# A change to a kernel

A Trainium2 kernel in raw Bass. Each change is traced through the code before it is run; then its result is given, and at the end why.

## The inputs

From the reference program:

~~~python
kernel_name = 'mk_adj_preln_d1_adj_r2_99bdff'
_drawn_inputs = setup_inputs
def setup_inputs(seed: int=0):
    np.random.seed(seed)
    _w = jnp.asarray
    def _rec_inputs():
        import jax
        import jax.numpy as jnp
        _gk = jax.random.key(seed)
        x = 7.22e-05 + 1 * jax.random.normal(jax.random.fold_in(_gk, 1), (16, 512, 512), jnp.float32)
        _a = jax.random.bernoulli(jax.random.fold_in(_gk, 2), 0.00390625, (16, 512, 512))
        _a = jnp.logical_or(_a, jnp.swapaxes(_a, -1, -2))
        _a = jnp.logical_or(_a, jnp.eye(512, dtype=bool))
        adj = _a.astype(jnp.int32)
        return (x, adj)
    x, adj = _rec_inputs()
    def _L0_gnn_setup():
        import jax, jax.numpy as jnp
        import numpy as np
        import math
        D_MODEL = 512
        N_HEADS = 16
        D_HEAD = D_MODEL // N_HEADS
        B, S = (4, 1024)
        key = jax.random.key(seed)
        ks = jax.random.split(key, 10)
        x = jax.random.normal(ks[0], (B, S, D_MODEL), dtype=jnp.float32)
        mask = jax.random.randint(ks[1], (B, S, S), 0, 2, dtype=jnp.int32)
        eye = jnp.eye(S, dtype=jnp.int32)[None]
        mask = jnp.maximum(mask, eye)
        std = 1.0 / math.sqrt(D_MODEL)
        Wq = jax.random.normal(ks[2], (D_MODEL, D_MODEL), dtype=jnp.float32) * std
        Wk = jax.random.normal(ks[3], (D_MODEL, D_MODEL), dtype=jnp.float32) * std
        Wv = jax.random.normal(ks[4], (D_MODEL, D_MODEL), dtype=jnp.float32) * std
        Wo = jax.random.normal(ks[5], (D_MODEL, D_MODEL), dtype=jnp.float32) * std
        bq = jnp.zeros((D_MODEL,), dtype=jnp.float32)
        bk = jnp.zeros((D_MODEL,), dtype=jnp.float32)
        bv = jnp.zeros((D_MODEL,), dtype=jnp.float32)
        bo = jnp.zeros((D_MODEL,), dtype=jnp.float32)
        return {'x': x, 'mask': mask, 'Wq': Wq, 'bq': bq, 'Wk': Wk, 'bk': bk, 'Wv': Wv, 'bv': bv, 'Wo': Wo, 'bo': bo}
    _L0_gnn_all = _L0_gnn_setup()
    _L0_gnn_in = {k: v for k, v in _L0_gnn_all.items() if k in ('Wq', 'bq', 'Wk', 'bk', 'Wv', 'bv', 'Wo', 'bo')}
    del _L0_gnn_all
    return {'x': x, 'adj': adj, 'L0_gnn_Wq': _L0_gnn_in['Wq'], 'L0_gnn_bq': _L0_gnn_in['bq'], 'L0_gnn_Wk': _L0_gnn_in['Wk'], 'L0_gnn_bk': _L0_gnn_in['bk'], 'L0_gnn_Wv': _L0_gnn_in['Wv'], 'L0_gnn_bv': _L0_gnn_in['bv'], 'L0_gnn_Wo': _L0_gnn_in['Wo'], 'L0_gnn_bo': _L0_gnn_in['bo']}
def setup_inputs(seed=0):
    import zlib
    import numpy as np
    out = dict(_drawn_inputs(seed))
    spreads = {'L0_gnn_bq': (0.0, 0.645),
     'L0_gnn_bk': (0.0, 0.8),
     'L0_gnn_bv': (0.0, 0.1),
     'L0_gnn_bo': (0.0, 0.1)}
    factors = {}
    for name, (base, spread) in spreads.items():
        noise = np.random.default_rng([zlib.crc32(name.encode()), seed]).standard_normal(out[name].shape)
        drawn = base * np.exp(spread * noise) if base else spread * noise
        out[name] = jnp.asarray(drawn.astype(out[name].dtype))
    for name, factor in factors.items():
        out[name] = (out[name] * factor).astype(out[name].dtype)
    return out
~~~

## The kernel

This version passes the check below. Parts that the changes do not touch are left out, as marked.

~~~python
from contextlib import ExitStack
import concourse.bass as bass
from concourse import mybir
ALU = mybir.AluOpType
ACT = mybir.ActivationFunctionType
F32 = mybir.dt.float32
F32R = mybir.dt.float32r
BF16 = mybir.dt.bfloat16
I32 = mybir.dt.int32
P = 128
HEADS = 16
GROUP = 4
NT = 4
SLOTS = 64
S1_AT, S2_AT = 35, 60
ADJ_AT = (17, 24, 30, 36)
FIRST_BIAS_AT = (26, 27, 28, 30)
FIRST_STATS_AT, FIRST_NORM_AT = (18, 20, 22, 24), (20, 22, 24, 26)
BIAS_AT = (24, 30, 36, 46)
STATS_AT, RSTD_AT, NORM_AT = (26, 35, 46, 55), (28, 37, 47, 56), (30, 43, 50, 60)
MASKED = -2.0 ** 100
LN_EPS = 1e-5
STACK = 96
P_RING = 10
PV_AT = {6: (0, 1), 14: (2, 3), 22: (4, 5), 30: (6, 7), 38: (8, 9), 46: (10, 11), 50: (12,), 58: (13, 14), 62: (15,)}
ON_GPSIMD, LAST_ON_GPSIMD = (4, 5, 6, 12, 13, 14, 15), (4, 12)
TILES = ([("o", t) for t in range(4)]
         + [("q", 0), ("k", 0), ("v", 0), ("q", 1), ("k", 1), ("v", 1), ("q", 2), ("k", 2),
            ("v", 2), ("q", 3), ("v", 3), ("k", 3)])
QKV_TILES = [x for x in TILES if x[0] != "o"]
QK_ORDER = [x for x in TILES if x[0] in "qk"]
TURNS = {1: [("h", 0, 0)], 5: [("h", 1, 0)], 8: [("c", 1, -1)], 10: [("h", 2, 0)], 13: [("h", 3, 0)],
         24: [("c", 2, -1)], 40: [("c", 3, -1)], 56: [("c", 0, 0)]}
RING = []
# ... lines 35 to 37 left out
LAST_OUT_AT = {20: (0, 0), 24: (0, 1), 37: (0, 2), 38: (0, 3), 39: (1, 0), 40: (1, 1), 41: (1, 2), 42: (1, 3), 50: (2, 0),
               52: (2, 1), 54: (2, 2), 56: (2, 3)}
O_HI_AT = {16: 0, 31: 1, 47: 2, 63: 3}
O_LO_AT = {17: 0, 32: 1, 48: 2, 63: 3}
C_AT = {4: (1, -1), 20: (2, -1), 36: (3, -1), 52: (0, 0)}
def attention_block(nc, x, adj, Wq, bq, Wk, bk, Wv, bv, Wo, bo, out):
    B, S, D = x.shape
    DH = D // HEADS
    SCALE = float(DH) ** -0.5
# ... lines 47 to 50 left out
    with ExitStack() as ctx:
        def sb(name, shape, dt):
            return ctx.enter_context(nc.sbuf_tensor(name, shape, dt))
        def sem(name):
            return ctx.enter_context(nc.semaphore(name))
# ... lines 56 to 67 left out
        adj_tile = turned[:, 2:4, :].rearrange("p a s -> p (a s)").bitcast(I32)
        bias_q = sb("bias_q", [P, NT, S], BF16)
        keep_k = sb("keep_k", [P, NT // 2, S], I32)
        probs = sb("probs", [P, P_RING, S], F32)
        part_hi = sb("part_hi", [P, S], F32R)
        part_lo = sb("part_lo", [P, S], F32R)
        y_tile = sb("y_tile", [P, 2, D], F32)
        cols = sb("cols", [P, 3 * NT + 1], F32)
        bq_col, bk_col, bv_col = (cols[:, NT * i:NT * i + NT] for i in range(3))
        minus_half = cols[:, 3 * NT:3 * NT + 1]
        bo_row = sb("bo_row", [P, D], F32)
        ident = sb("ident", [P, P], F32)
        ident_b = ident[:].bitcast(BF16).rearrange("p (q two) -> p q two", two=2)[:, :, 1]
        stats = sb("stats", [P, 6], F32)
        mean_var = sb("mean_var", [P, 2, 2], F32)
        rstd = sb("rstd", [P, 2, 1], F32)
        neg_max = sb("neg_max", [P, 2, 16], F32)
        exp_sum = sb("exp_sum", [P, 16], F32)
        c_all = sb("c_all", [P, 16], F32)
        c_parts = sb("c_parts", [P, 2, 16], F32R)
        c_rows = sb("c_rows", [32, P], F32R)
        ps1 = ctx.enter_context(nc.psum_tensor("ps1", [P, 3, S], F32))
        ps2 = ctx.enter_context(nc.psum_tensor("ps2", [P, 2, S], F32))
        psP = ctx.enter_context(nc.psum_tensor("psP", [P, 2, S], F32))
        psO = ctx.enter_context(nc.psum_tensor("psO", [P, S], F32))
        w_in = {n: [sem(f"w{n}_in{h}") for h in range(2)] for n in "qkvo"}
        cols_in, cols_turned, cols_done = sem("cols_in"), sem("cols_turned"), sem("cols_done")
        bo_in, ones_done = sem("bo_in"), sem("ones_done")
        w_hi_done = {n: sem(f"w{n}_hi_done") for n in "qkvo"}
        w_lo_done = {n: [sem(f"w{n}_lo_done{h}") for h in range(2)] for n in "qkvo"}
        ones_set = sem("ones_set")
        last_y_in = [sem("last_y_in2"), sem("last_y_in3")]
        ident_done = sem("ident_done")
        x_in = [sem(f"x_in{t}") for t in range(NT)]
        adj_in, first_adj_in = sem("adj_in"), [sem(f"first_adj_in{t}") for t in range(NT)]
        y_in = [sem("y_in0"), sem("y_in1")]
        y_out = [sem("y_out0"), sem("y_out1")]
        stack_in = {"q": sem("q_stack_in"), "k": sem("k_stack_in")}
        first_stack_in = {n: [sem(f"first_{n}_stack_in{g}") for g in range(NT)] for n in "qk"}
        c_in = sem("c_in")
        stats_done, aggr_done = sem("stats_done"), sem("aggr_done")
        var_done, rstd_done, norm_done = sem("var_done"), sem("rstd_done"), sem("norm_done")
        h_turned, h_hi_done, h_lo_done = sem("h_turned"), sem("h_hi_done"), sem("h_lo_done")
        bias_done = sem("bias_done")
        m_in, keep_done = [sem("m_in0"), sem("m_in1")], sem("keep_done")
        qkv_done, out_done = sem("qkv_done"), sem("out_done")
        qk_hi_done, qk_lo_done = sem("qk_hi_done"), sem("qk_lo_done")
        v_done = sem("v_done")
        scores1, masked_max, exp1_done = sem("scores1"), sem("masked_max"), sem("exp1_done")
        ln_done, c_sum_done, c_hi_done, c_lo_done = sem("ln_done"), sem("c_sum_done"), sem("c_hi_done"), sem("c_lo_done")
        c_turned, c_rows_done = sem("c_turned"), sem("c_rows_done")
        scores2, exp2_done = sem("scores2"), sem("exp2_done")
        vector_masked, gpsimd_masked = sem("vector_masked"), sem("gpsimd_masked")
        pv_done, o_hi_done, o_lo_done = sem("pv_done"), sem("o_hi_done"), sem("o_lo_done")
        y_plus_bo, y_done = sem("y_plus_bo"), sem("y_done")
        w_staged = {"q": probs[:, 0:4, :], "k": probs[:, 4:8, :], "v": v_sb[:, 2:6, :], "o": probs[:, 0:4, :]}
        LAST = B - 1
        last_turn_bank = (B * len(RING) + RING.index(("c", 3, -1))) % 3
        last_out = [psP[:, 0, :], psP[:, 1, :]] + [ps1[:, i, :] for i in range(3) if i != last_turn_bank]
        def x_view(b, t):
            return x_tile[:, t, :]
        def x_landed(b, t):
            return x_in[t], 16 * (b + 1)
        def adj_view(b, t):
            if b == 0 and t > 0:
                return keep_k[:, t - 1, :] if t < 3 else y_tile[:, 0, :].bitcast(I32)
            return adj_tile
        def adj_landed(b, t):
            return (adj_in, 16 * (4 * b + t - 3)) if b else (first_adj_in[t], 16)
        def y_view(b, t):
            return x_tile[:, t, :] if b == LAST and t >= 2 else y_tile[:, t % 2, :]
        def turns(k, u):
            if k == 0:
                return [x for x in TURNS.get(u, ()) if x[0] != "h"] + ([("h", u // 2, 0)] if u in (1, 3, 5, 7) else [])
            return TURNS.get(u, ())
        def stack_loaded(b, kind, g):
            return (stack_in[kind], 192 * (4 * b + g - 3)) if b else (first_stack_in[kind][g], 192)
        def part_of(b, i):
            if b == 0:
                return oT_hi[:, i % 4, :], oT_lo[:, i % 4, :]
            if i in (0, 4):
                return y_tile[:, 0, :].bitcast(F32R), y_tile[:, 1, :].bitcast(F32R)
            if i in (1, 3, 5):
                return (oT_hi[:, 2, :], oT_lo[:, 2, :]) if i == 1 else (oT_hi[:, 3, :], oT_lo[:, 3, :])
            if i in (2, 6):
                return part_hi[:], part_lo[:]
            return v_sb[:, (4 * b + 4) % 6, :].bitcast(F32R), v_sb[:, (4 * b + 5) % 6, :].bitcast(F32R)
        def part_user_before(b, i):
            if b == 0:
                return (0, i - 4) if i >= 4 else None
            if i >= 4 and i < 7:
                return (b, {4: 0, 5: 3, 6: 2}[i])
            if b == 1:
                return (0, 4 + {1: 2, 3: 3}[i]) if i in (1, 3) else None
            return (b - 1, 6) if i == 2 else None
        def products(u):
            at = {0: (0, 4), 1: (4, 8), 3: (8, 12)} if u // 4 * 4 + 2 in PV_AT else {0: (0, 3), 1: (3, 6), 2: (6, 9), 3: (9, 12)}
            return range(*at.get(u % 4, (0, 0)))
        def tile_at(k, T):
            if k == 0:
                return QKV_TILES[T - 2] + (0,) if 2 <= T < 14 else None
            kind, n = TILES[T]
            b = k - 2 if kind == "o" else k
            return (kind, n, b) if have(b) and (kind != "o" or b != LAST) else None
        def qkv_before(b, kind, n):
            return 12 * b + QKV_TILES.index((kind, n))
        def have(b):
            return 0 <= b < B
        def due(count):
            return max(count, 0)
        def pass1(k, u):
            return (k, u - S1_AT) if u >= S1_AT else (k - 1, u + SLOTS - S1_AT)
        def bank1(k, item):
            if k == 0 and item[0] == "h":
                return ps1[:, item[1] % 3, :]
            return ps1[:, (k * len(RING) + RING.index(item)) % 3, :]
        def pass2(k, u):
            return (k, u - S2_AT) if u >= S2_AT else (k - 1, u + SLOTS - S2_AT)
        def on_gpsimd(b, n):
            return n % 16 in (LAST_ON_GPSIMD if b == LAST and n >= 32 else ON_GPSIMD)
        gpsimd_counts = [0]
        for i in range(SLOTS * B):
            gpsimd_counts.append(gpsimd_counts[-1] + on_gpsimd(i // SLOTS, i % SLOTS))
        def gpsimd_before(n):
            return gpsimd_counts[max(n, 0)]
        def vector_before(n):
            return max(n, 0) - gpsimd_counts[max(n, 0)]
        def load_stack(queue, b, i, pieces=("hi0", "lo", "hi1"), heads=range(GROUP)):
            if not have(b):
                return
            kind, g = QK_ORDER[i]
            stack = q_stack if kind == "q" else k_stack
            lo_row = 64 if kind == "q" else 32
            hi_rows = [r for r in (0, 32, 64) if r != lo_row]
            queue.wait_ge(scores2, due(64 * (b - 1) + 16 * (g + 1)))
            for piece in pieces:
                if piece == "lo":
                    queue.wait_ge(qk_lo_done, due(8 * b + i + 1))
                    row, part = lo_row, part_of(b, i)[1]
                else:
                    queue.wait_ge(qk_hi_done, due(8 * b + i + 1))
                    row, part = hi_rows[int(piece[2])], part_of(b, i)[0]
                for j in heads:
                    queue.dma_start(stack[row:row + 32, g, j, :].bitcast(F32),
                                    part[32 * j:32 * j + 32, :].bitcast(F32)).then_inc(stack_loaded(b, kind, g)[0], 16)
        def halves(b, g):
            return [slice(0, S // 2), slice(S // 2, S)] if (b, g) == (LAST, NT - 1) else [slice(0, S)]
        def blocks(step, first):
            for k in range(first, B + 2):
                step(k, k % 2)
        block = ctx.enter_context(nc.Block())
        @block.sync
        def _(sp):
            def load_x(b, t):
                if have(b):
                    row = 4 * b + t
                    sp.wait_ge(h_turned, due(4 * (b - 1) + t + 1))
                    sp.dma_start(x_view(b, t), x_rows[bass.ds(row, 1)].rearrange("a p d -> (a p) d")
                                 ).then_inc(x_landed(b, t)[0], 16)
            def load_adj(b, t):
                if have(b):
                    row = 4 * b + t
                    if b > 0:
                        sp.wait_ge(bias_done, 4 * b + t)
                        sp.wait_ge(keep_done, 2 * b)
                    sp.dma_start(adj_view(b, t), adj_rows[bass.ds(row, 1)].rearrange("a p d -> (a p) d")
                                 ).then_inc(adj_landed(b, t)[0], 16)
            def turn_mask(b, half):
                if have(b):
                    sp.wait_ge(bias_done, 4 * b + 4)
                    sp.wait_ge(keep_done, due(2 * b - 1 + half))
                    sp.wait_ge(vector_masked, due(vector_before(64 * (b - 1) + 48 + 8 * half + 4)))
                    for t in range(NT):
                        sp.dma_start_transpose(turned[:, half::2, P * t:P * t + P],
                                               bias_q[:, t, 2 * P * half:2 * P * half + 2 * P]).then_inc(m_in[half], 16)
            def load_y(b, t):
                if have(b):
                    row = 4 * b + t
                    if b == LAST and t >= 2:
                        sp.wait_ge(h_turned, 4 * B)
                    else:
                        sp.wait_ge(y_out[t % 2], due(16 * (2 * b + t // 2)))
                    sp.dma_start(y_view(b, t), x_rows[bass.ds(row, 1)].rearrange("a p d -> (a p) d")
                                 ).then_inc(last_y_in[t - 2] if b == LAST and t >= 2 else y_in[t % 2], 16)
            def store_y(b, t):
                if have(b):
                    row = 4 * b + t
                    sp.wait_ge(y_done, due(4 * b + t + 1))
                    sp.dma_start(out_rows[bass.ds(row, 1)].rearrange("a p d -> (a p) d"), y_view(b, t)
                                 ).then_inc(y_out[t % 2], 16)
            def load_weight(n, w):
                if n == "o":
                    sp.wait_ge(w_lo_done["q"][0], 1)
                    sp.wait_ge(w_lo_done["q"][1], 1)
                for h in range(2):
                    sp.dma_start(w_staged[n][:, 2 * h:2 * h + 2, :], w.rearrange("(t p) d -> p t d", p=P)[:, 2 * h:2 * h + 2, :]
                                 ).then_inc(w_in[n][h], 16)
            def load_ones(g):
                sp.wait_ge(ones_set, 1)
                sp.dma_start(k_stack[STACK:STACK + 2, g].bitcast(F32), oT_hi[0:2].bitcast(F32)).then_inc(ones_done, 16)
            def step(k, parity):
                for u in range(SLOTS):
                    if u in (12, 14, 16, 18) and k > 0: load_x(k + 1, (u - 12) // 2)
                    if k == 0 and u == 27: load_weight("o", Wo)
                    if k == 0 and u == 47:
                        sp.dma_start(bo_row[:], bo.rearrange("(a d) -> a d", a=1).to_broadcast([P, D])).then_inc(bo_in, 16)
                    if u in ADJ_AT and k: load_adj(k, ADJ_AT.index(u))
                    if u < 20 and u % 4 == 1 and u >= 5: store_y(k - 2, (u - 5) // 4)
                    if u in (7, 11) and k - 2 != LAST: load_y(k - 2, (u + 1) // 4)
                    if u in ((44, 46) if k - 1 == LAST else (56, 57)):
                        if have(k):
                            sp.wait_ge(*stack_loaded(k, "q", 2))
                        load_y(k - 1, u % 2 if have(k) else (u - 44) // 2)
                    if u in (48, 50) and k - 1 == LAST: load_y(LAST, (u - 44) // 2)
                    if u == (49 if k else 35): turn_mask(k, 0)
                    if u == (58 if k else 36): turn_mask(k, 1)
                    if u in (8, 10, 12) and k > 1 and have(k - 1):
                        load_stack(sp, k - 1, 7, (("hi0",), ("lo",), ("hi1",))[(u - 8) // 2])
                    if u % 4 == 1 and u > 1:
                        done = tile_at(k, u // 4 - 1)
                        if done == ("k", 0, 0):
                            load_stack(sp, 0, 1, ("lo",))
                        elif done in (("q", 2, 0), ("k", 2, 0)):
                            load_stack(sp, 0, QK_ORDER.index(done[:2]), ("lo", "hi1"))
                        elif done and done[0] in "qk" and (done[:2] != ("q", 3) or k == 0):
                            load_stack(sp, done[2], QK_ORDER.index(done[:2]))
                    if u == 59 and k > 0 and have(k):
                        load_stack(sp, k, 6)
            for t in range(NT):
                load_x(0, t)
            load_weight("q", Wq)
            load_weight("k", Wk)
            for g in range(NT):
                load_ones(g)
            load_weight("v", Wv)
            for t in range(NT):
                load_x(1, t)
            for t in range(NT):
                load_adj(0, t)
            blocks(step, first=0)
            for s in y_out:
                sp.wait_ge(s, 16 * 2 * B)
        @block.gpsimd
        def _(pool):
            nc.gpsimd.memset(ident[:], 0.0).then_inc(ident_done, 1)
            nc.gpsimd.memset(minus_half, -0.5).then_inc(ident_done, 1)
            pool.wait_ge(ident_done, 2)
            nc.gpsimd.affine_select(out=ident[:], in_=ident[:], compare_op=ALU.not_equal, fill=1.0, base=0,
                                    pattern=[[-1, P]], channel_multiplier=1).then_inc(ident_done, 1)
            def form_rstd(b, t):
                if have(b):
                    pool.wait_ge(aggr_done, due(4 * b + t + 1))
                    nc.gpsimd.tensor_scalar(mean_var[:, t % 2, 1:2], mean_var[:, t % 2, 1:2], LN_EPS, None, ALU.add
                                            ).then_inc(var_done, 1)
                    pool.wait_ge(var_done, due(4 * b + t + 1))
                    nc.gpsimd.tensor_tensor(rstd[:, t % 2, :], mean_var[:, t % 2, 1:2], minus_half, ALU.pow
                                            ).then_inc(rstd_done, 1)
            def add_bo(b, t):
                if have(b):
                    if b == LAST:
                        pool.wait_ge(c_lo_done, 4 * B)
                    if b == LAST and t >= 2:
                        pool.wait_ge(last_y_in[t - 2], 16)
                    else:
                        pool.wait_ge(y_in[t % 2], due(16 * (2 * b + t // 2 + 1)))
                    nc.gpsimd.tensor_tensor(y_view(b, t), y_view(b, t), bo_row[:], ALU.add
                                            ).then_inc(y_plus_bo, 1)
            def split_lo(n):
                for h in range(2):
                    pool.wait_ge(w_hi_done[n], h + 1)
                    part = slice(2 * h, 2 * h + 2)
                    nc.gpsimd.tensor_tensor(w_lo[n][:, part, :], w_staged[n][:, part, :], w_hi[n][:, part, :].bitcast(F32), ALU.subtract
                                            ).then_inc(w_lo_done[n][h], 1)
            def mask(b, n):
                kt = n % 16 // 4
                if n < 16 and n % 4 == 0:
                    pool.wait_ge(keep_done, due(2 * b + kt // 2 + 1))
                pool.wait_ge(exp2_done, due(64 * b + n + 1))
                bits = probs[:, (SLOTS * b + n) % P_RING, :].bitcast(I32)
                nc.gpsimd.tensor_tensor(bits, bits, keep_k[:, kt // 2, :], ALU.mult).then_inc(gpsimd_masked, 1)
            def form_keep(b, half):
                if have(b):
                    pool.wait_ge(m_in[half], 64 * (b + 1))
                    pool.wait_ge(vector_masked, due(vector_before(64 * (b - 1) + 48 + 8 * half + 8)))
                    pool.wait_ge(gpsimd_masked, due(gpsimd_before(64 * (b - 1) + 48 + 8 * half + 8)))
                    nc.gpsimd.tensor_scalar(keep_k[:, half, :], turned[:, 2 + half, :], -1.0 / MASKED, 1.0, ALU.mult, ALU.add
                                            ).then_inc(keep_done, 1)
            def step(k, parity):
                for u in range(SLOTS):
                    if u in (55, 62): form_keep(k, (u - 55) // 7)
                    if k == 0 and u == 8: split_lo("q")
                    if k == 0 and u == 49: split_lo("o")
                    at = RSTD_AT if k else FIRST_STATS_AT
                    if u in at: form_rstd(k + 1, at.index(u))
                    if k == 1 and u == 61: pool.wait_ge(bo_in, 16)
                    b, n = pass2(k, u)
                    if have(b) and on_gpsimd(b, n):
                        mask(b, n)
                    if u == 10 and k - 2 != LAST: add_bo(k - 2, 2)
                    if u == 15 and k - 2 != LAST: add_bo(k - 2, 3)
                    if u == (46 if k - 1 == LAST else 61): add_bo(k - 1, 0)
                    if u == (54 if k - 1 == LAST else 63): add_bo(k - 1, 1)
                    if u in (54, 55) and k - 1 == LAST: add_bo(LAST, u - 52)
            pool.wait_ge(ident_done, 3)
            nc.gpsimd.memset(oT_hi[0:2].bitcast(F32), 1.0).then_inc(ones_set, 1)
            pool.wait_ge(ones_set, 1)
            for t in range(NT):
                form_rstd(0, t)
            pool.wait_ge(rstd_done, 4)
            blocks(step, first=0)
        @block.scalar
        def _(act):
            def wait_stack_loaded(k, i):
                kind, n = QK_ORDER[i]
                act.wait_ge(*stack_loaded(k, kind, n))
            def load_c(b, g):
                if have(b):
                    act.wait_ge(c_rows_done, due(4 * b + g + 1))
                    for part in range(2):
                        act.dma_start(q_stack[STACK + part:STACK + part + 1, g, :, :].rearrange("a j (t q) -> a (j t) q", q=P).bitcast(F32),
                                      c_rows[16 * part:16 * part + 16, :].bitcast(F32)).then_inc(c_in, 16)
            nc.scalar.preload_act_table_set("natural_log_exp_and_others")
            for i, vector in enumerate((bq, bk, bv)):
                act.dma_start(c_rows[NT * i:NT * i + NT, :].bitcast(F32), vector.rearrange("(t p) -> t p", p=P)).then_inc(cols_in, 16)
            def split_weight(n, h):
                act.wait_ge(w_in[n][h], 16)
                part = slice(2 * h, 2 * h + 2)
                nc.scalar.activation(w_hi[n][:, part, :], w_staged[n][:, part, :], ACT.Identity).then_inc(w_hi_done[n], 1)
            def step(k, parity):
                for u in range(SLOTS):
                    if k == 0:
                        if u in (4, 8): split_weight("q", u // 8)
                        if u in (9, 10): split_weight("k", u - 9)
                        if u == 11:
                            act.wait_ge(cols_turned, 1)
                            nc.scalar.activation(cols[:, 0:3 * NT], ps2[:, 0, 0:3 * NT], ACT.Identity).then_inc(cols_done, 1)
                            act.wait_ge(cols_done, 1)
                        if u in (12, 14): split_weight("v", u // 14)
                        if u in (48, 50): split_weight("o", (u - 48) // 2)
                        if u == 59:
                            for n in "ko":
                                act.wait_ge(w_lo_done[n][0], 1)
                                act.wait_ge(w_lo_done[n][1], 1)
                    b, n = pass1(k, u - 1) if u else pass1(k - 1, SLOTS - 1)
                    if have(b):
                        g, qt, j = n // 16, n % 16 // 4, n % 4
                        col = 4 * j + qt
                        act.wait_ge(masked_max, due(64 * b + n + 1))
                        if n % 16 == 0:
                            act.wait_ge(ln_done, due(4 * b + g))
                        item = bank1(k if u else k - 1, ("s", (u - 1) % SLOTS))
                        nc.scalar.activation(item, item, ACT.Exp, scale=-1.0,
                                             bias=neg_max[:, g % 2, col:col + 1],
                                             accum_out=exp_sum[:, col:col + 1]).then_inc(exp1_done, 1)
                        if n % 16 == 15:
                            act.wait_ge(exp1_done, due(64 * b + n + 1))
                            act.wait_ge(c_lo_done, due(4 * b + g))
                            nc.scalar.activation(c_all[:], exp_sum[:], ACT.Ln).then_inc(ln_done, 1)
                    if k == 0 and 37 <= u < 45:
                        load_stack(act, 0, 4 + (u - 37) // 4, ("hi0",), [(u - 37) % 4])
                    if u in O_HI_AT and have(k - 1):
                        g = O_HI_AT[u]
                        act.wait_ge(pv_done, due(16 * (k - 1) + 4 * g + 4))
                        if g == 0:
                            act.wait_ge(out_done, due(4 * (k - 1)))
                        if k == 1:
                            wait_stack_loaded(0, 4 + g)
                        if have(k) and g >= 2:
                            wait_stack_loaded(k, {2: 1, 3: 5}[g])
                        for i, half in enumerate(halves(k - 1, g)):
                            act.wait_ge(o_lo_done, due(4 * (k - 1) + g + i))
                            nc.scalar.activation(oT_hi[:, g, half], psO[:, half], ACT.Identity, bias=bv_col[:, g:g + 1]).then_inc(o_hi_done, 1)
                    if u % 4 == 0:
                        T = (u // 4 - 1) % 16
                        kind, n, b = tile_at(k if u else k - 1, T) or (None, None, None)
                        if kind in ("q", "k"):
                            i = QK_ORDER.index((kind, n))
                            act.wait_ge(qkv_done, due(qkv_before(b, kind, n) + 1))
                            if part_user_before(b, i):
                                wait_stack_loaded(*part_user_before(b, i))
                            if b > 0 and i == 0:
                                act.wait_ge(bias_done, 4)
                                act.wait_ge(y_out[0], due(32 * (b - 1)))
                            if b > 0 and i in (1, 3):
                                act.wait_ge(out_done, due(4 * (b - 1)))
                            if b > 0 and i == 7:
                                act.wait_ge(pv_done, 16 * (b - 1) + 15)
                            bias = (bq_col if kind == "q" else bk_col)[:, n:n + 1]
                            if (kind, n, b) == ("q", 0, 0):
                                act.wait_ge(ones_done, 16 * NT)
                            nc.scalar.activation(part_of(b, i)[0], psP[:, T % 2, :], ACT.Identity, bias=bias).then_inc(qk_hi_done, 1)
                            if (kind, n, b) == ("k", 0, 0):
                                load_stack(act, 0, 1, ("hi0", "hi1"))
                        elif kind == "v" and b > 0 and n < 2:
                            act.wait_ge(qkv_done, due(qkv_before(b, kind, n) + 1))
                            act.wait_ge(pv_done, due(16 * (b - 1)))
                            if b > 1:
                                wait_stack_loaded(b - 1, 7)
                            nc.scalar.activation(v_sb[:, (4 * b + n) % 6, :], psP[:, T % 2, :], ACT.Identity).then_inc(v_done, 1)
                    b, n = pass2(k, u)
                    if have(b):
                        if n % 4 == 2:
                            act.wait_ge(pv_done, due(16 * b + (n - 2) // 4 - 1))
                        act.wait_ge(scores2, due(64 * b + n + 1))
                        nc.scalar.activation(probs[:, (SLOTS * b + n) % P_RING, :], ps2[:, n % 2, :], ACT.Exp, scale=SCALE
                                             ).then_inc(exp2_done, 1)
                    for kind, n, rel in turns(k, u - 1):
                        if kind == "c":
                            load_c(k + rel, n)
                    for kind, n, rel in turns(k, u):
                        if kind == "h" and have(k):
                            act.wait_ge(h_turned, due(4 * k + n + 1))
                            if n == 0:
                                act.wait_ge(qkv_done, due(12 * k))
                            nc.scalar.activation(hT_hi[:, :, P * n:P * n + P], bank1(k, (kind, n, rel)).rearrange("p (t q) -> p t q", q=P),
                                                 ACT.Relu).then_inc(h_hi_done, 1)
            blocks(step, first=0)
        @block.vector
        def _(dve):
            def wait_stack_loaded(k, i):
                kind, n = QK_ORDER[i]
                dve.wait_ge(*stack_loaded(k, kind, n))
            def ln_stats(b, t):
                if have(b):
                    dve.wait_ge(*x_landed(b, t))
                    dve.wait_ge(aggr_done, due(4 * b + t))
                    nc.vector.bn_stats(stats[:], x_view(b, t)).then_inc(stats_done, 1)
                    dve.wait_ge(norm_done, due(4 * b + t - 1))
                    dve.wait_ge(stats_done, due(4 * b + t + 1))
                    nc.vector.bn_aggr(mean_var[:, t % 2, :], stats[:]).then_inc(aggr_done, 1)
            def normalise(b, t):
                if have(b):
                    dve.wait_ge(rstd_done, due(4 * b + t + 1))
                    nc.vector.tensor_scalar(x_view(b, t), x_view(b, t), mean_var[:, t % 2, 0:1],
                                            rstd[:, t % 2, :], ALU.subtract, ALU.mult).then_inc(norm_done, 1)
            def form_bias(b, t):
                if have(b):
                    dve.wait_ge(m_in[0], due(64 * b))
                    dve.wait_ge(m_in[1], due(64 * b))
                    dve.wait_ge(masked_max, due(64 * (b - 1) + 48 + 4 * t + 4))
                    dve.wait_ge(*adj_landed(b, t))
                    nc.vector.tensor_scalar(bias_q[:, t, :], adj_view(b, t), 0.0, MASKED, ALU.is_equal, ALU.mult
                                            ).then_inc(bias_done, 1)
            def form_c(b, g):
                dve.wait_ge(ln_done, due(4 * b + g + 1))
                nc.vector.tensor_tensor(c_all[:], neg_max[:, g % 2, :], c_all[:], ALU.subtract).then_inc(c_sum_done, 1)
                dve.wait_ge(c_sum_done, due(4 * b + g + 1))
                dve.wait_ge(c_turned, due(4 * b + g))
                nc.vector.tensor_scalar(c_parts[:, 0, :], c_all[:], 1.0 / SCALE, None, ALU.mult).then_inc(c_hi_done, 1)
                dve.wait_ge(c_hi_done, due(4 * b + g + 1))
                nc.vector.scalar_tensor_tensor(out=c_parts[:, 1, :], in0=c_all[:], scalar=1.0 / SCALE,
                                               in1=c_parts[:, 0, :].bitcast(F32), op0=ALU.mult, op1=ALU.subtract
                                               ).then_inc(c_lo_done, 1)
            def take_turn(k, kind, n, rel):
                b = k + rel
                if not have(b):
                    return
                if kind == "h":
                    dve.wait_ge(h_hi_done, due(4 * b + n + 1))
                    nc.vector.scalar_tensor_tensor(
                        out=hT_lo[:, :, P * n:P * n + P], in0=bank1(k, (kind, n, rel)).rearrange("p (t q) -> p t q", q=P), scalar=0.0,
                        in1=hT_hi[:, :, P * n:P * n + P].bitcast(F32), op0=ALU.max, op1=ALU.subtract
                    ).then_inc(h_lo_done, 1)
                elif kind == "c":
                    dve.wait_ge(c_turned, due(4 * b + n + 1))
                    dve.wait_ge(c_in, due(32 * (4 * b + n)))
                    nc.vector.tensor_copy(c_rows[:], bank1(k, (kind, n, rel))[0:32, 0:P]).then_inc(c_rows_done, 1)
            def split_lo(n, h):
                dve.wait_ge(w_hi_done[n], h + 1)
                part = slice(2 * h, 2 * h + 2)
                nc.vector.tensor_tensor(w_lo[n][:, part, :], w_staged[n][:, part, :], w_hi[n][:, part, :].bitcast(F32), ALU.subtract
                                        ).then_inc(w_lo_done[n][h], 1)
            def step(k, parity):
                for u in range(SLOTS):
                    if k == 0:
                        if u == 3: normalise(0, 3)
                        if u in (9, 10): split_lo("k", u - 9)
                        if u in (14, 15): split_lo("v", u - 14)
                        if u == 12:
                            dve.wait_ge(cols_done, 1)
                    for kind, n, rel in turns(k, u):
                        if kind == "c":
                            take_turn(k, kind, n, rel)
                    b, n = pass1(k, u)
                    if have(b):
                        g, qt, j = n // 16, n % 16 // 4, n % 4
                        col = 4 * j + qt
                        if g == 0 and j == 0:
                            dve.wait_ge(bias_done, due(4 * b + qt + 1))
                        dve.wait_ge(scores1, due(64 * b + n + 1))
                        nc.vector.tensor_tensor_reduce(bank1(k, ("s", u)), bank1(k, ("s", u)), bias_q[:, qt, :], -SCALE, 3.0e38,
                                                       ALU.add, ALU.min, neg_max[:, g % 2, col:col + 1]
                                                       ).then_inc(masked_max, 1)
                    b, n = pass2(k, u - 1) if u else pass2(k - 1, SLOTS - 1)
# ... lines 562 to 593 left out
                    if u % 4 == 1 and u != 17 or u == 18:
                        T = (u // 4 - 1) % 16
                        done = tile_at(k if u >= 4 else k - 1, T)
                        if k - 2 == LAST and T < NT:
                            done = ("o", T, LAST)
                        kind, n, b = done or (None, None, None)
                        if kind == "o":
                            dve.wait_ge(out_done, due(4 * b + n + 1))
# ... lines 602 to 608 left out
                        elif kind in ("q", "k"):
                            i = QK_ORDER.index((kind, n))
                            dve.wait_ge(qk_hi_done, due(8 * b + i + 1))
                            bias = (bq_col if kind == "q" else bk_col)[:, n:n + 1]
# ... lines 613 to 623 left out
                    at = BIAS_AT if k else FIRST_BIAS_AT
                    if u in at: form_bias(k, at.index(u))
                    at = STATS_AT if k else FIRST_STATS_AT
                    if u in at: ln_stats(k + 1, at.index(u))
                    at = NORM_AT if k else FIRST_NORM_AT
                    if u in at: normalise(k + 1, at.index(u))
            ln_stats(0, 0)
            ln_stats(0, 1)
# ... lines 632 to 638 left out
        def _(pe):
            def wait_tile_out(k, T):
                while tile_at(k, T) is None:
                    k, T = (k, T - 2) if T >= 2 else (k - 1, T + 14)
                    if k < 0:
                        return
                kind, n, b = tile_at(k, T)
                if kind == "o":
                    pe.wait_ge(y_done, due(4 * b + n + 1))
                elif kind == "v":
                    pe.wait_ge(v_done, due(4 * b + n + 1))
                else:
                    i = QK_ORDER.index((kind, n))
                    pe.wait_ge(qk_hi_done, due(8 * b + i + 1))
                    pe.wait_ge(qk_lo_done, due(8 * b + i + 1))
            def wait_bank1(k, item):
                if k == 0 and item[0] == "h":
# ... lines 656 to 658 left out
                    return
                at = k * len(RING) + RING.index(item) - 3
                while at >= 0:
                    kb, i = divmod(at, len(RING))
# ... lines 663 to 679 left out
            def three_products(acc, w_h, w_l, m_h, m_l, kt):
                nc.tensor.matmul(acc, w_h, m_h, start=(kt == 0), stop=False)
                nc.tensor.matmul(acc, w_h, m_l, start=False, stop=False)
                return nc.tensor.matmul(acc, w_l, m_h, start=False, stop=(kt == NT - 1))
            def project(k, u):
                T = u // 4
                if tile_at(k, T) is None:
                    return
                for i in products(u):
                    product(k, T, i // 3, i % 3)
            def product(k, T, kt, i):
                kind, n, b = tile_at(k, T)
                if kt == 0 and i == 0:
                    wait_tile_out(*((k, T - 2) if T >= 2 else (k - 1, T + 14)))
# ... lines 694 to 696 left out
                if i == 0 and b == 0 and n == 0 and kt % 2 == 0:
                    pe.wait_ge(w_hi_done[kind], kt // 2 + 1)
                if i == (2 if kind in "qk" else 1) and b == 0 and n == 0 and kt % 2 == 0:
                    pe.wait_ge(w_lo_done[kind][kt // 2], 1)
                if i == 0 and T == 0 and kind == "o":
# ... lines 702 to 704 left out
                rows = slice(P * n, P * n + P)
                if kind in "qk":
                    w_h, w_l, m_h, m_l = w_hi[kind][:, kt, rows], w_lo[kind][:, kt, rows], hT_hi[:, kt, :], hT_lo[:, kt, :]
                elif kind == "v":
# ... lines 709 to 730 left out
            def project_last(g, n):
                half = (g == NT - 1 and n >= 2)
                pe.wait_ge(o_hi_done, 4 * LAST + g + 1 + half)
                pe.wait_ge(o_lo_done, 4 * LAST + g + 1 + half)
                if g == 0 and n < 2:
                    pe.wait_ge(y_done, 4 * LAST - 1 + n)
                elif g == 0:
                    pe.wait_ge(exp1_done, 64 * B)
                rows = slice(P * n, P * n + P)
                last = three_products(last_out[n], oT_hi[:, g, rows], oT_lo[:, g, rows], w_hi["o"][:, g, :], w_lo["o"][:, g, :], g)
                if g == NT - 1:
                    last.then_inc(out_done, 1)
# ... lines 743 to 797 left out
_INS = ['x', 'adj', 'L0_gnn_Wq', 'L0_gnn_bq', 'L0_gnn_Wk', 'L0_gnn_bk', 'L0_gnn_Wv', 'L0_gnn_bv', 'L0_gnn_Wo', 'L0_gnn_bo']
def kernel(**inputs):
# ... lines 800 to 805 left out
    for name in _INS:
        a = _np.ascontiguousarray(inputs[name])
        arrays[f"in_{name}_dram"] = a
        args.append(nc.dram_tensor(f"in_{name}_dram", a.shape, _mybir.dt.from_np(a.dtype), kind="ExternalInput").ap())
    out = nc.dram_tensor("out_0_dram", inputs["x"].shape, _mybir.dt.float32, kind="ExternalOutput").ap()
# ... lines 811 to 814 left out
~~~

## The check

Each version is built for the chip and then run in the instruction-level simulator with its race detector on. The run must end, and the outputs must be finite and agree with the reference within bounds. A version can fail by a data race, a semaphore race, a deadlock, NaN or inf, wrong values, a read of memory that it has not written, or a refusal by the build. The simulator fills memory that was never written with NaN and refuses most reads of bytes that still belong to an earlier tile. The race detector takes semaphore waits and drains, with what follows from them, as order. Queue order serves between TensorE's matmuls and transposes, except in the row-tile case below; on another engine it does not order a compute instruction's write after an earlier compute instruction's read, whatever the distance. It also counts as data races, when nothing orders them, two engines on one PSUM bank and 32-partition quadrant, reads included; two matmuls from different row tiles of one tiling mode into one bank and quadrant; and two Pool instructions in which different Q7 cores both read or both write the same 16 partitions, the cores being counted from each operand's start partition. A wait on an engine's compute instruction covers its earlier compute instructions. Most reads of SBUF or PSUM bytes last written under another tensor's name are refused, padding included.

## Change 1, to the kernel above

~~~diff
--- before.py
+++ after.py
@@ -200,6 +200,8 @@
             lo_row = 64 if kind == "q" else 32
             hi_rows = [r for r in (0, 32, 64) if r != lo_row]
             queue.wait_ge(scores2, due(64 * (b - 1) + 16 * (g + 1)))
+            if b > 0:
+                queue.wait_ge(stack_in[kind], 192 * (4 * b + g - 4))
             for piece in pieces:
                 if piece == "lo":
                     queue.wait_ge(qk_lo_done, due(8 * b + i + 1))
@@ -282,7 +284,7 @@
                     if u == (49 if k else 35): turn_mask(k, 0)
                     if u == (58 if k else 36): turn_mask(k, 1)
                     if u in (8, 10, 12) and k > 1 and have(k - 1):
-                        load_stack(sp, k - 1, 7, (("hi0",), ("lo",), ("hi1",))[(u - 8) // 2])
+                        load_stack(sp, k - 1, 7, ((), ("lo",), ("hi1",))[(u - 8) // 2])
                     if u % 4 == 1 and u > 1:
                         done = tile_at(k, u // 4 - 1)
                         if done == ("k", 0, 0):
@@ -290,9 +292,9 @@
                         elif done in (("q", 2, 0), ("k", 2, 0)):
                             load_stack(sp, 0, QK_ORDER.index(done[:2]), ("lo", "hi1"))
                         elif done and done[0] in "qk" and (done[:2] != ("q", 3) or k == 0):
-                            load_stack(sp, done[2], QK_ORDER.index(done[:2]))
+                            load_stack(sp, done[2], QK_ORDER.index(done[:2]), ("hi0", "lo", "hi1") if k == 0 else ("lo", "hi1"))
                     if u == 59 and k > 0 and have(k):
-                        load_stack(sp, k, 6)
+                        load_stack(sp, k, 6, ("lo", "hi1"))
             for t in range(NT):
                 load_x(0, t)
             load_weight("q", Wq)
@@ -423,6 +425,10 @@
                             act.wait_ge(exp1_done, due(64 * b + n + 1))
                             act.wait_ge(c_lo_done, due(4 * b + g))
                             nc.scalar.activation(c_all[:], exp_sum[:], ACT.Ln).then_inc(ln_done, 1)
+                    b, T = (k, (u - 1) // 4 - 1) if u > 4 else (k - 1, 15)
+                    done = tile_at(b, T) if u > 0 and b > 0 else None
+                    if done and done[0] in "qk":
+                        load_stack(act, done[2], QK_ORDER.index(done[:2]), ("hi0",), [(u - 1) % 4])
                     if k == 0 and 37 <= u < 45:
                         load_stack(act, 0, 4 + (u - 37) // 4, ("hi0",), [(u - 37) % 4])
                     if u in O_HI_AT and have(k - 1):
~~~

### Trace

1. The diff, in order.
 - `load_stack`: for `b > 0` each call also waits `stack_in[kind] >= 192 * (4 * b + g - 4)`.
 - SP, u = 8: the piece list for stack 7 becomes `()`.
 - SP, u % 4 == 1: for k > 0 only `("lo", "hi1")` is issued.
 - SP, u == 59: stack 6 keeps `("lo", "hi1")`.
 - ACT: a new block before the `O_HI_AT` block issues one head of `hi0` per slot, touching `q_stack`/`k_stack`, `part_of(b, i)[0]`, `stack_in`, `scores2` and `qk_hi_done`.

2. Are all 12 DMAs of a stack still issued? For k = 1, q0 is T = 4, so ACT takes heads 0..3 at u = 21..24, and SP gives 8 more: 12 * 16 = 192. T = 15 (k3) falls at u = 1..4 of the next k with b = k - 1. At u = 61..63 T = 14 would reach only three heads, but `TILES[14]` is ("v", 3), which loads nothing. For batch 15, k3 is loaded at k = 16, and at k = 17 `have(16)` is false. Batch 0 keeps its own path. The totals hold.

3. Does the new wait make the shared semaphore ambiguous or circular? For b = 1, g = 0 it is 192 * 0. For q1 it is 192, met only when all of q0 has landed. Stack n + 1 of a kind cannot increment before 192 * n is reached, so the two queues cannot fill each other's count. ACT needs q0 from SP at u = 33; SP issues its part at u = 21 after `qk_lo_done`. SP's waits between, such as `bias_done` 5 at u = 24, rest on DVE form_bias at u = 24, which needs `masked_max` 52, produced by the same engine earlier. No cycle shows here.

4. Does ACT's `hi0` read finished bytes? `queue.wait_ge(qk_hi_done, due(8 * b + i + 1))` covers the activation that wrote the part at the slot before (u = 20 for q0). The views and dtypes are those of the existing DMA. Legal.

5. Now the other wait in `load_stack`, on ACT: `scores2 >= 64 * (b - 1) + 16 * (g + 1)`. With b = k = 1, pass 2 works on batch 0 with n = u + 4 while u < 60, and ACT has already waited `scores2 >= n + 1` in previous slots.
 - q0, u = 21: needs 16; at u = 20 n = 24, so 25 was reached.
 - q1, u = 33: needs 32; at u = 32 n = 36.
 - q2, u = 45: needs 48; at u = 44 n = 48, so 49 was reached.
 - k2, u = 49: needs 48, met.
 - q3, T = 13, u = 57: (57 - 1) // 4 - 1 = 13; needs 64. At u = 56 n = 60, so only 61 is guaranteed.

6. Can `scores2` reach 64 while ACT stands at u = 57? It needs the score tile n = 63. ACT reads each tile from `ps2[:, n % 2, :]`, and `ps2` has two banks. Tile 61 sits in bank 1, and 63 uses bank 1 too. The exp of 61 is
 `nc.scalar.activation(probs[...], ps2[:, n % 2, :], ACT.Exp, ...)`
 in the pass-2 part of slot u = 57, which comes after the new `load_stack` in the same slot. ACT's waits are in program order, so exp 61 has not been issued.

7. Must TensorE wait for exp 61 before writing tile 63? The line that does so is in a left-out part of the TensorE code. The printed lines leave little choice: without it, tile 63 would overwrite tile 61 in the same bank while ACT reads, which the Trainium skill's PSUM page describes as a collision between two engines on one bank and quadrant, and the passing version could not be race free. Tiles 61 and 62 may go ahead after exp 59 and 60, giving `scores2` = 63. Tile 63 then needs exp 61.

8. The cycle: ACT at k = 1, u = 57 waits for `scores2 >= 64`; TensorE waits for exp 61; exp 61 is behind ACT's wait. The old load of stack 6 was on SP at u = 59 precisely at n = 63, and SP blocking there did not hold up the exps. Moving its `hi0` to ACT at u = 57 removes that freedom.

9. Remaining place: k3 at u = 1 of k = 2 needs 64 for b = 1; its pass-2 slots are already past n = 63 of batch 0, so it would be met. The empty-piece call at u = 8 only waits.

10. Ranking: no data or semaphore race appears in the earlier slots of k = 1, and the build sees nothing illegal. The cycle at u = 57 is certain on every schedule, subject to the unseen but necessary `ps2` reuse wait. The forecast is a run that stops in the second step with ACT and TensorE waiting on each other.

Verdict before the run: it deadlocks (chance of passing: 4 in 100).

### Result

The version deadlocked.

~~~text
DeadlockException: Deadlock detected!
simulate(): machine quiescent with 25 timeline(s) still parked — deadlock:
  core 0 I-12183: parked on SemWait { wait: SyncWait { sync_type: semaphore, id: 170, ant_name: Some("scores1"), wait_mode: sem_ge_imm, wait_value: Some(90), wait_reg: None }, receive_overhead_ns: 7 }
  core 0 I-18351: parked on SemWait { wait: SyncWait { sync_type: semaphore, id: 180, ant_name: Some("exp2_done"), wait_mode: sem_ge_imm, wait_value: Some(62), wait_reg: None }, receive_overhead_ns: 29 }
  core 0 I-2638: parked on SemWait { wait: SyncWait { sync_type: semaphore, id: 180, ant_name: Some("exp2_done"), wait_mode: sem_ge_imm, wait_value: Some(62), wait_reg: None }, receive_overhead_ns: 35 }
[cut]
~~~

## Trying a fix

Steps 5 to 8 hold: both `exp2_done` waits for 62 lack exp 61, held behind ACT's `load_stack` at k = 1, u = 57; `scores1` 90 is DVE's u = 60. The message is cut. Stack 6's `hi0` must follow the slot-59 exp.

~~~diff
--- before.py
+++ after.py
@@ -428,6 +428,8 @@
                     b, T = (k, (u - 1) // 4 - 1) if u > 4 else (k - 1, 15)
                     done = tile_at(b, T) if u > 0 and b > 0 else None
-                    if done and done[0] in "qk":
+                    if done and done[0] in "qk" and done[:2] != ("q", 3):
                         load_stack(act, done[2], QK_ORDER.index(done[:2]), ("hi0",), [(u - 1) % 4])
+                    if k > 0 and u >= 60:
+                        load_stack(act, k, 6, ("hi0",), [u - 60])
                     if k == 0 and 37 <= u < 45:
                         load_stack(act, 0, 4 + (u - 37) // 4, ("hi0",), [(u - 37) % 4])
~~~

At u = 60 ACT has already waited for `scores2` 64 * k before the exp of slot 59, so the moved wait holds nothing up. Slots 60 to 63 issue four heads, and with SP's eight the total stays 192. The new `stack_in` wait needs only q2, issued by u = 48. The next user of `part_hi` comes at u = 32 of the next step. The residual risk is a wait in left-out code. Chance of passing: 88 in 100.

The patched version passed the check.

The run confirms that the patched version ends with no race or wrong value in the simulator; it was not run on a chip. The patch cures the fault: ACT reaches stack 6 only after the exp of slot 59. The try said that `hi0` "must follow the slot-59 exp", which is stricter than the cycle shown: that cycle is broken once exp 61, in slot 57, is ahead of the wait. A place between the two was not run, and would rest on TensorE waits that are left out. It gives up only the issue of q3's `hi0` at slots 57 to 60, for 60 to 63; that DMA stays on ACT, as the change intended. The printed code shows no other place to mend.

## Why change 1 failed

A queue must not wait for a count that needs a later instruction of the same queue. Here the count comes from the `scores2` wait in `load_stack`, and the later instruction is the exp in the pass-2 part of the slot. Before the change, SP alone made that wait for q3, at u = 59, where it held up no exp. A chip would hang too: the cycle is made of semaphore waits and in-order queues.

The trace in hindsight. The forecast was right. Steps 5 to 8 decided it, and they hold. The recounts agree, including the slots of q0, q1, q2 and k2, the stack total of 192, and k3 at u = 1. Step 7 rested on a left-out TensorE wait for the reuse of `ps2`, and said so; that line stays unseen, but the deadlock fits it. The trace named no second fault, and the pass of the patched version shows none.

To carry over. When a DMA issue with its waits moves to an engine that also does compute, check that the awaited count does not depend on a later instruction of that engine; here, on an exp that frees a two-bank PSUM ring.
